# A change to a kernel

A Trainium2 kernel in raw Bass. Each change is traced through the code before it is run; then its result is given, and at the end why.

## The inputs

The reference program's inputs, by name, type and shape:

~~~text
x: float32 [12500, 32]
src: int32 [412500]
dst: int32 [412500]
edge_type_86: int32 [412500]
L0_gnn_attn_w: float32 [64]
L1_gnn_weight: float32 [16, 32, 32]
L1_gnn_w_comp: float32 [86, 16]
L1_gnn_self_loop_weight: float32 [32, 32]
L1_gnn_A1_w: float32 [32, 32]
L1_gnn_A1_b: float32 [32]
L1_gnn_A2_w: float32 [32, 32]
L1_gnn_A2_b: float32 [32]
L1_gnn_rel_emb: float32 [86, 32]
~~~

## The kernel

This version passes the check below. Parts that the changes do not touch are left out, as marked.

~~~python
from contextlib import ExitStack
import concourse.bass as bass
from concourse import mybir
fp32 = mybir.dt.float32
bf16 = mybir.dt.bfloat16
fp16 = mybir.dt.float16
fp32r = mybir.dt.float32r
u32 = mybir.dt.uint32
ALU = mybir.AluOpType
ACT = mybir.ActivationFunctionType
AX = mybir.AxisListType
P = 128
N, D, E = 12500, 32, 412500
RELS, BASES = 86, 16
J = 98
NP = P * J
K = 62
GROUPS = 52
T = K * GROUPS
EP = P * T
EB = 512
NEB = EP // EB
SB = 14
SH = SB // 2
# ... lines 25 to 27 left out
KT = T - GROUPS1 * K1
NE = 2
KG = K1 - NE
NB = 4
QUADS = GROUPS // NB
F0 = D + 1
W0 = D + 2
R8 = 8
NS = 16
RP = -(-RELS // R8)
SLOTS = RP * R8
X1 = R8
Y = D + 1
M1 = X1 + Y
W1 = M1 + R8 * D
STORED = (RP - 1) * W1 + M1 + (RELS - (RP - 1) * R8) * D
S1 = Y + 1
CN = S1 + SLOTS
CHUNKS = 7
TB = 3
JQ = J // CHUNKS
WC = RELS * D + CN
PB = 512 // D
BIG = 1.0e38
FAR = 4.0e6
SLOPE = 0.01
S0, H0 = 0, 1
PC, BATCH, PARTS0, PARTS1 = 18, 4, 2, 3
AHEAD0 = 6
KP = K - PC
LOWS, HIGHS, TALL = 8, 13, 2
FP = D + 1
COLS0 = (GROUPS - NB) * PC
BATCHES0 = COLS0 // BATCH
HT = HIGHS + HIGHS % 2
TAIL0 = 6
EPS = 1e-5
assert 2 * (GROUPS - NB + 1) == J and PB == 2 * R8 and CN % 2 == 0 and GROUPS1 % 2 == 0 and 0 < KT < K1
assert J == LOWS * (HIGHS - 1) + TALL and COLS0 % BATCH == 0 and 2 * BATCH <= PC - AHEAD0 + 1 and HIGHS <= NS
assert E <= EP and T * (P - 1) < E and N <= NP and EP % EB == 0 and J % SB == 0
class Order:
    def __init__(self, engine, sem):
        self.engine, self.sem, self.count = engine, sem, 0
    def done(self, ins):
        ins.then_inc(self.sem, 1)
        self.count += 1
        self.engine.wait_ge(self.sem, self.count)
def build(nc, x, src, dst, etype, attn_w, weight, w_comp, self_w, a1_w, a1_b, a2_w, a2_b, rel_emb, out):
    def dram(name, shape, dt=fp32):
        return nc.dram_tensor(name, shape, dt, kind="Internal").ap()
    src_d = dram("src_padded", (EP, 1), u32)
# ... lines 79 to 82 left out
    end_d = dram("end_of_partition", (1 + P,))
    feat0_d = dram("layer0_rows", (NP, F0))
    sdst_d = dram("dst_scores", (NP, 1))
    z0_d = dram("dst_score_at_starts", (EP, 1))
# ... lines 87 to 89 left out
    z1_d = dram("y_in_h_at_starts", (EP, Y))
    codes_d = dram("codes_of_built", (P, 3 * GROUPS1 * NE), fp16)
    r1_d = dram("layer1_scans", (EP, 2 * D))
    with ExitStack() as ctx:
        def sb(name, shape, dt=fp32):
            return ctx.enter_context(nc.sbuf_tensor(name, shape, dt))
        def rounded(name, shape, of, at):
            return nc.alloc_sbuf_tensor_at(name, shape, fp32r, offset=nc.lookup_mloc(of).addr + 4 * at)
        def sem(name):
            return ctx.enter_context(nc.semaphore(name))
# ... lines 100 to 104 left out
        ZW = K * Y // 2 + 1
# ... lines 106 to 138 left out
        ylast = sb("last_y_in_h", [P, Y])
        code_u = sb("code_u", [P, PC], u32)
        high_u = sb("high_u", [P, PC], u32)
        code = sb("code", [P, 2, PC], fp16)
        identh = sb("identity_h", [P, P], fp16)
        lowid_u = sb("low_id_u", [P, LOWS], u32)
        lowid = sb("low_id", [P, LOWS])
        rel_u = sb("slot_u", [P, NS], u32)
        slots = sb("slot", [P, NS])
        neglow = sb("minus_low_id", [P, LOWS])
        unit = one[:, 12:13]
        rel = sb("relation_of_edge", [P, 2, K1], u32)
# ... lines 151 to 154 left out
        LOW = 25800
        AW = LOW + T
        arena = sb("arena", [P, AW])
        sdst_e = arena[:, LOW:AW]
        def view(at, shape, dt=None):
            n = 1
            for s in shape:
                n *= s
            assert at + n <= AW
            v = arena[:, at:at + n]
            if dt is not None:
                v = v.bitcast(dt)
                shape = shape[:-1] + [shape[-1] * (2 if dt == bf16 else 1)]
            if len(shape) == 2:
                v = v.rearrange("p (a b) -> p a b", b=shape[1])
            if len(shape) == 3:
                v = v.rearrange("p (a b c) -> p a b c", b=shape[1], c=shape[2])
            return v
        place_at = [0]
        def take(shape, dt=None):
            v = view(place_at[0], shape, dt)
            n = 1
            for size in shape:
                n *= size
            place_at[0] += n
            return v
        srci, eti, dsti, dstf = (view(i * T, [T], dt) for i, dt in enumerate((u32, u32, u32, None)))
        samples = view(4 * T, [NEB])
        junk = sdst_e[:, 0:T]
        coded = sdst_e[:, 2400:2400 + 3 * GROUPS1 * NE // 2 + 1].bitcast(fp16)[:, 0:3 * GROUPS1 * NE]
        coded_n, coded_h = (coded[:, i * GROUPS1 * NE:(i + 1) * GROUPS1 * NE] for i in range(2))
        coded_r = coded[:, 2 * GROUPS1 * NE:3 * GROUPS1 * NE].rearrange("p (g e) -> p g e", e=NE)
        blocks = view(0, [SB, EB])
        le = view(SB * EB, [SH, EB])
        par = view(4 * T + NEB, [T], u32)
        sq0 = sdst_e[:, 0:J * D].rearrange("p (j c) -> p j c", c=D)
        rowi = eti
        z0 = view(0, [T])
        place_at[0] = 0
        g0_from_top = view(LOW - NB * K * F0, [NB, K, F0])
        g0 = [g0_from_top[:, NB - 1 - b, :, :] for b in range(NB)]
        feat0 = agg[:, :, :].rearrange("p j c -> p (j c)")[:, 0:J * F0].rearrange("p (j c) -> p j c", c=F0)
        r0 = take([K, W0])
        r0t = take([D + 1, K + 1])
# ... lines 199 to 204 left out
        m0 = take([2, K + 1])
        place_at[0] = -(-place_at[0] // 8) * 8
        onehot = [rounded(f"onehot{i}", [P, LOWS, BATCH * P], arena, place_at[0] + i * LOWS * BATCH * P)
                  for i in range(2)]
        place_at[0] += 2 * LOWS * BATCH * P
        HEAD = TALL * FP * HT + (TAIL0 - TALL) * FP * (HIGHS - 1)
        TAILS = (LOWS - TAIL0) * FP * (HIGHS - 1)
        heads = [rounded("part_high", [P, HEAD], shared, 0), rounded("part_low", [P, HEAD], h, 0)]
        tails = [rounded(f"part_tail{i}", [P, TAILS], arena, place_at[0] + i * TAILS) for i in range(PARTS0)]
        place_at[0] += PARTS0 * TAILS
        assert place_at[0] <= LOW - NB * K * F0 and HEAD <= WC and HEAD <= J * D and TAILS % 8 == 0
        def part_tall(i):
            return heads[i][:, 0:TALL * FP * HT].rearrange("p (a c b) -> p a c b", a=TALL, c=FP)
        def part_wide(i):
            return heads[i][:, TALL * FP * HT:HEAD].rearrange("p (a c b) -> p a c b", a=TAIL0 - TALL, c=FP)
        def part_tail(i):
            return tails[i][:, :].rearrange("p (a c b) -> p a c b", a=LOWS - TAIL0, c=FP)
        def part_of_low(i, a):
            if a < TALL:
                return part_tall(i)[:, a, :, :]
            if a < TAIL0:
                return part_wide(i)[:, a - TALL, :, :]
            return part_tail(i)[:, a - TAIL0, :, :]
        spare0 = agg[:, :, :].rearrange("p j c -> p (j c)")
        picked = [spare0[:, i * HIGHS * FP:(i + 1) * HIGHS * FP].rearrange("p (c a) -> p c a", c=FP) for i in range(2)]
        spare0 = spare0[:, 2 * HIGHS * FP:]
        high0 = [spare0[:, i * PC * HIGHS:(i + 1) * PC * HIGHS].rearrange("p (k a) -> p k a", a=HIGHS) for i in range(2)]
        spare0 = spare0[:, 2 * PC * HIGHS:]
        ct = spare0[:, 0:3 * P]
        cy, cn, cd, cf = (spare0[:, lo * P:hi * P] for lo, hi in ((3, 4), (4, 5), (5, 7), (7, 8)))
        tab = agg[:, :, :].rearrange("p j c -> p (j c)")[:, 0:J * F0].rearrange("p (j c) -> p j c", c=F0)
        tb = view(0, [TB, RP, W1])
        place_at[0] = TB * RP * W1
        hsp = take([J + 1, P], bf16)
        hT = take([TB, P], bf16)
        of_built = take([3 * GROUPS1 * NE // 2 + 1]).bitcast(fp16)
        code_n, high_n, code_r = (of_built[:, i * GROUPS1 * NE:(i + 1) * GROUPS1 * NE].rearrange(
            "p (g e) -> p g e", e=NE) for i in range(3))
        table1 = [take([J, D // 2], bf16)]
        centered = zeros[:, 0:JQ * D].rearrange("p (j c) -> p j c", c=D)
        squares = zeros[:, JQ * D:2 * JQ * D].rearrange("p (j c) -> p j c", c=D)
        place_at[0] = 0
        g1 = take([2, K1, W1])
        at, tiles = 0, []
        for a, b in ((K1, Y), (K1, 2 * D), (D, K1 + 1), (Y, K1 + 1), (D, KT + 1), (Y, KT + 1)):
            tiles.append(shared[:, at:at + a * b].rearrange("p (a b) -> p a b", b=b))
            at += a * b
        z1, r1, r1t, contx, r1t_tail, contx_tail = tiles
        after_tiles = at
        lg = take([K1])
# ... lines 255 to 257 left out
        LW = Y + R8
        pr = spare[:, 0:K1 * LW].rearrange("p (k c) -> p k c", c=LW)
        ct1 = spare[:, K1 * LW:K1 * LW + 2 * P]
        cn1 = spare[:, K1 * LW + 2 * P:K1 * LW + 3 * P]
        sums1 = view(0, [J, 2 * D])
        place_at[0] = 0
        def part(region, shape, dt=None):
            n, at = shape[-1], place_at[0]
            if len(shape) == 2:
                n *= shape[0]
            if dt is not None:
                n //= 2
            place_at[0] += n
            v = region[:, at:at + n]
            v = v if dt is None else v.bitcast(dt)
            return v if len(shape) == 1 else v.rearrange("p (a b) -> p a b", b=shape[1])
        built = agg[:, :, :].rearrange("p j c -> p (j c)")
        wbas = part(built, [BASES * D])[0:D, :]
# ... lines 276 to 284 left out
        high1 = part(built, [NE, NS])
        place_at[0] = K1 * LW + 3 * P
        table1.append(part(spare, [J, D], bf16))
        place_at[0] = after_tiles
        table1.append(part(shared, [J, D], bf16))
        onehot1 = part(shared, [LOWS, NE * P], bf16)
        xTs = view(J * 2 * D, [2, JQ * P])[0:D, :, :]
        ps = ctx.enter_context(nc.psum_tensor("ps", [P, 8, 512], fp32))
        counted = ps[:, 6:8, :].rearrange("p b c -> p (b c)")[:, 0:NEB]
# ... lines 294 to 298 left out
        b0t = by_column[:, 0:D * (K + 1)].rearrange("p (c k) -> p c k", k=K + 1)
        assert D * (K + 1) <= 4 * 512
        codes = ps[:, 4, 0:BATCH * P // 2].bitcast(fp16)
        neg0p, slope0 = (ps[:, 5, i * K:(i + 1) * K] for i in range(2))
        sum0 = ps[:, 5, 2 * K:3 * K + 1]
# ... lines 304 to 315 left out
        found1 = [ps[:, i, 0:HIGHS * D] for i in (2, 4, 5)[0:NE]]
        codes_n = ps[:, 3, 0:NE * P // 2].bitcast(fp16)
        codes_r = ps[:, 3, NE * P // 2:NE * P].bitcast(fp16)
        xTp = ps[0:D, 3, 0:P]
        coefp = ps[:, 3, P:P + NE * (BASES + Y)].rearrange("p (e c) -> p e c", c=BASES + Y)
# ... lines 321 to 348 left out
        s_var = sem("s_var")
        s_std = sem("s_std")
        s_sdst = sem("s_sdst")
        s_sdst_d = sem("s_sdst_d")
        s_feat0 = sem("s_feat0")
        s_feat0_d = sem("s_feat0_d")
        s_zero_d = sem("s_zero_d")
        s_zero1_d = sem("s_zero1_d")
        s_z0_d = sem("s_z0_d")
        s_z0 = sem("s_z0")
        s_z0p = sem("s_z0p")
        s_y0init = sem("s_y0init")
        s_idx_first = sem("s_idx_first")
        s_idx0 = [sem(f"s_idx0_{i}") for i in range(NB)]
        s_g0 = [sem(f"s_g0_{i}") for i in range(NB)]
        s_g0_free = sem("s_g0_free")
        s_tab = sem("s_tab")
        s_parts0 = sem("s_parts0")
        s_code = sem("s_code")
        s_codes = sem("s_codes")
        s_onehot = sem("s_onehot")
        s_found = sem("s_found")
        s_picked = sem("s_picked")
        s_d0 = sem("s_d0")
        s_x0 = sem("s_x0")
        s_sde = sem("s_sde")
        s_scan0 = sem("s_scan0")
        s_r0 = sem("s_r0")
        s_r0_d = [sem(f"s_r0_d{i}") for i in range(NB)]
        s_r0_free = sem("s_r0_free")
        s_cin = sem("s_cin")
        s_ct = sem("s_ct")
        s_cd = sem("s_cd")
        s_cx = sem("s_cx")
        s_cback = sem("s_cback")
        s_cb = sem("s_cb")
        s_crow = sem("s_crow")
        s_ce = sem("s_ce")
        s_cex = sem("s_cex")
        s_cfix = sem("s_cfix")
        s_cfix_d = sem("s_cfix_d")
        s_src_d = sem("s_src_d")
        s_wparts = sem("s_wparts")
# ... lines 392 to 444 left out
        STEP = 2 * TB
        ready = [0] + list(range(TB + 1, J - 1, STEP)) + [J]
        PARTS = len(ready) - 1
        part_of = [q for q in range(PARTS) for _ in range(ready[q], ready[q + 1])]
        cols = [0] + [r - 1 for r in ready[1:-1]] + [J]
        assert all(c % TB == 0 for c in cols[:-1]) and max(b - a for a, b in zip(ready, ready[1:])) <= JQ
        AHEAD = 2 * JQ
        ZEROED = 16 * (GROUPS + J // 2)
        INDEX, START = 10, 10
# ... lines 454 to 457 left out
        def sums_landed(q):
            return 16 * (ready[q + 1] - ready[q] + JQ)
        def edges(ap, lo, hi):
            return ap[lo * T:hi * T].rearrange("(p t) -> p t", t=T)
        def nodes(ap, lo, hi):
            return ap[lo * J:hi * J, :].rearrange("(p j) c -> p j c", j=J)
        def flat(ap):
            return ap.rearrange("p c k -> p (c k)")
        def by_edge(ap):
            return ap[:, :, 1:].rearrange("p c k -> p k c")
        def spread(ap, shape):
            return ap.unsqueeze(len(ap.shape)).to_broadcast(shape)
        block = ctx.enter_context(nc.Block())
        @block.sync
# ... lines 472 to 480 left out
            def load_edges(tile, ap, landed):
                ap = ap.bitcast(u32)
                for lo, hi in cuts:
                    sp.dma_start(tile[lo:hi, :], edges(ap, lo, hi)).then_inc(landed, 16)
                sp.dma_start(tile[whole:P, 0:e_rest],
                             ap[whole * T:E].rearrange("(p t) -> p t", p=1)).then_inc(landed, 16)
# ... lines 487 to 549 left out
            def store0(b, g, turn):
                sp.wait_ge(s_r0, g + 1)
                if g + NB < GROUPS:
                    sp.dma_start(idx[:, b, :], src_c[:, bass.ds((g + NB) * K, K)]).then_inc(s_idx0[b], 16)
                sp.dma_start(r0_c[:, bass.ds(g * K, K), :], r0).then_inc(s_r0_d[b], 16)
                sp.wait_ge(s_r0_d[b], 16 * turn)
                sp.sem_inc(s_r0_free, 1)
                sp.dma_start(z1_h[:, bass.ds(g * 2, 2), :], zeros[:, 0:K * Y // 2].unsqueeze(1).to_broadcast([P, 2, K * Y // 2])) \
                    .then_inc(s_zero1_d, 16)
            t_j = table_d.rearrange("(p j r) c -> p j (r c)", j=J, r=RP)
            def clear_unused(g):
                sp.dma_start(t_j[:, bass.ds(g * 2, 2), STORED:RP * W1],
                             zeros[:, 0:RP * W1 - STORED].unsqueeze(1).to_broadcast([P, 2, RP * W1 - STORED])) \
                    .then_inc(s_zero1_d, 16)
# ... lines 564 to 574 left out
            def store_table(b, n):
                sp.wait_ge(s_ev_act, 6 * n + 12)
                sp.wait_ge(s_ev_dve, 3 * n + 6)
                sp.dma_start(t_j[:, bass.ds(n, 1), 0:STORED].rearrange("p a c -> p (a c)"),
                             tb[:, b, :, :].rearrange("p r c -> p (r c)")[:, 0:STORED]).then_inc(s_tb[b], 16)
# ... lines 580 to 600 left out
            def load1(at, k=K1):
                sp.dma_start(z1[:, 0:k, :], z1_c[:, bass.ds(at, k), :]).then_inc(s_z1, 16)
            def load_rel(b, at, k=K1):
                sp.dma_start(rel[:, b, 0:k], rel_c[:, bass.ds(at, k)]).then_inc(s_rel[b], 16)
            def store1(b, g, turn, k=K1):
                sp.wait_ge(s_r1, g + 1)
                sp.dma_start(r1_c[:, bass.ds(g * K1, k), :], r1[:, 0:k, :]).then_inc(s_r1_d[b], 16)
                sp.wait_ge(s_r1_d[b], 16 * turn)
                sp.sem_inc(s_r1_free, 1)
# ... lines 610 to 651 left out
        def _(pool):
            def gather(tile, table, index, done):
                pool.indirect_dma_start(tile, None, table, bass.IndirectOffsetOnAxis(ap=index, axis=0)) \
                    .then_inc(done, 16)
            pool.iota(nid_u[:, :], [[1, J]], base=0, channel_multiplier=J).then_inc(s_pool_init, 1)
            pool.iota(cbase_u[:, :], [[0, 1]], base=0, channel_multiplier=T).then_inc(s_pool_init, 1)
            pool.iota(rel_u[:, :], [[1, NS]], base=0, channel_multiplier=0).then_inc(s_pool_init, 1)
            pool.iota(lowid_u[:, :], [[P, LOWS]], base=0, channel_multiplier=1).then_inc(s_pool_init, 1)
            pool.memset(ident[:, :], 0.0).then_inc(s_pool_init, 1)
            pool.wait_ge(s_pool_init, 5)
# ... lines 662 to 664 left out
            def first0(b, lo=0, hi=K):
                pool.wait_ge(s_idx_first, 1)
                for k in range(lo, hi):
                    gather(g0[b][:, k, :], feat0_d, idx[:, b, k:k + 1], s_g0[b])
# ... lines 669 to 676 left out
            for j in range(J):
                if j % SH == 0 and j >= SB:
                    pool.wait_ge(s_blk_used, j // SH - 1)
                gather(blocks[:, j % SB, :], dst_b, kblk[:, j:j + 1], s_blk[j // SH % 2])
# ... lines 681 to 683 left out
            def score_at_start(j):
                pool.indirect_dma_start(z0_d, bass.IndirectOffsetOnAxis(ap=scat[:, j:j + 1], axis=0),
                                        small[:, j:j + 1], None, bounds_check=EP - 1, oob_is_err=False) \
                    .then_inc(s_z0_d, 16)
# ... lines 688 to 701 left out
            def fix(rows, width, all_stored, groups, turn):
                pool.wait_ge(all_stored, groups + 1)
                gather(crow[:, 0:width], rows, cedge_u[:, 0:1], s_crow)
                pool.wait_ge(s_cfix, turn)
                pool.indirect_dma_start(rows, bass.IndirectOffsetOnAxis(ap=cedge_u[:, 0:1], axis=0),
                                        cfix[:, 0:width], None).then_inc(s_cfix_d, 16)
                pool.wait_ge(s_cfix_d, 16 * turn)
# ... lines 709 to 720 left out
            for b in range(2):
                pool.wait_ge(s_idx1[b], 16)
                pool.wait_ge(s_g1_free, b + 1)
                for k in range(KG):
                    if b == 0 and k == TB * RP:
                        pool.wait_ge(s_table1, 1)
                    gather(g1[:, b, k, :], table_d, idx[:, b, k:k + 1], s_g1[b])
# ... lines 728 to 745 left out
        def _(act):
# ... lines 747 to 750 left out
                act.wait_ge(s_var, i + 1)
                act.activation(rstd[:, at], small[:, at], ACT.Sqrt).then_inc(s_std, 1)
            act.wait_ge(s_in, 8 * 16)
            act.activation(dstf, dsti, ACT.Copy).then_inc(s_dstf, 1)
            act.wait_ge(s_pool_init, 6)
            act.activation(identb[:, :], ident[:, :], ACT.Copy).then_inc(s_identb, 1)
            act.wait_ge(s_wps, 1)
            per = 5
            for q in range(0, D, per):
                n = min(per, D - q)
                act.activation(wall[0:D, 0:RELS * D].rearrange("i (r o) -> i o r", o=D)[:, q:q + n, :],
                               ps[0:D, q // per, 0:n * RELS].rearrange("i (o r) -> i o r", r=RELS),
                               ACT.Copy).then_inc(s_wrel, 1)
            act.activation(wall[:, RELS * D:RELS * D + Y], ps[0:D + 1, 6, 3 * RELS:3 * RELS + Y], ACT.Copy)
            act.activation(wall[:, RELS * D + S1:RELS * D + S1 + RELS], ps[0:D + 1, 6, 2 * RELS:3 * RELS], ACT.Copy).then_inc(s_wrel, 1)
            act.wait_ge(s_wrel, 8)
            act.wait_ge(s_w, 112)
            act.activation(rest, wall[:, :], ACT.Copy).then_inc(s_wrel, 1)
            act.wait_ge(s_wparts, 1)
            act.wait_ge(s_z0, 16)
            act.activation(z0p, z0, ACT.Copy).then_inc(s_z0p, 1)
            def soft0(g, u):
                b = u % 2
                act.wait_ge(s_d0, g + 1)
                act.activation(x0b, d0[:, K:2 * K], ACT.Exp)
                act.activation(x0x[:, :, 1:K + 1], d0[:, 0:K].unsqueeze(1).to_broadcast([P, D + 1, K]), ACT.Exp) \
                    .then_inc(s_x0, 1)
                act.wait_ge(s_r0_free, g + 1)
                act.activation(r0[:, :, D + 1], m0[:, b, 1:K + 1], ACT.Copy)
                act.wait_ge(s_scan0, g + 1)
                act.activation(r0[:, :, 0:D + 1], by_edge(r0t), ACT.Copy).then_inc(s_r0, 1)
            for it in range(0, QUADS - 1):
                for u in range(NB):
                    soft0(NB * it + u, u)
            for u in range(NB):
                soft0(GROUPS - NB + u, u)
            act.wait_ge(s_cd, 1)
            act.activation(cd[0:D + 1, :], cd[0:D + 1, :], ACT.Exp).then_inc(s_cx, 1)
            act.wait_ge(s_ce, 1)
            act.activation(one[:, 9:11], one[:, 9:11], ACT.Exp).then_inc(s_cex, 1)
            def root(c):
                at = slice(ready[c], ready[c + 1])
                act.wait_ge(s_sqrt_in, 1 + c)
                act.activation(rstd[:, at], small[:, at], ACT.Sqrt).then_inc(s_sqrt, 1)
            root(0)
            act.sem_inc(s_ev_act, 6)
            def take_transposed(b):
                act.activation(hT[:, b, :], ps[:, 7, 0:2 * P], ACT.Copy).then_inc(s_hT, 1)
            act.wait_ge(s_tp, 1)
            take_transposed(0)
            def slot(n, b):
                act.wait_ge(s_tp, n + 2)
                act.wait_ge(s_pnode, n + 1)
                take_transposed((b + 1) % TB)
                act.wait_ge(s_tb_free, n + 1)
                for q in (0, 2, 4):
                    act.wait_ge(s_pbank, 6 * n + q + 1)
                    act.activation(tb[:, b, 2 * q:2 * q + 2, M1:W1], ps[:, q, :].rearrange("p (r c) -> p r c", r=2),
                                   ACT.Copy).then_inc(s_ev_act, 1)
                act.wait_ge(s_pnode, n + 2)
                act.activation(tb[:, b, :, X1:X1 + D], h[:, bass.ds(n, 1), :].to_broadcast([P, RP, D]),
                               ACT.Copy).then_inc(s_ev_act, 1)
                act.activation(tb[:, b, :, 0:X1], ps[:, 6, S1:CN].rearrange("p (r a) -> p r a", a=R8),
                               ACT.Copy).then_inc(s_ev_act, 1)
                act.activation(yhat[:, bass.ds(n, 1), :].rearrange("p a c -> p (a c)"), ps[:, 6, 0:Y],
                               ACT.Copy).then_inc(s_ev_act, 1)
            for c in range(PARTS):
                if c == 1:
# ... lines 819 to 827 left out
            def relation(b, turn, k=K1):
                act.wait_ge(s_rel[b], 16 * turn)
                act.activation(relp[b][:, 0:k], rel[:, b, 0:k], ACT.Copy)
            def y_starts(g, k=K1, same=contx, y=zp):
                act.activation(same[:, :, 1:], cont[:, bass.ds(g * K1, k)].unsqueeze(1).to_broadcast([P, Y, k]),
                               ACT.Copy)
                act.activation(y[:, :, 0], ylast[:, :], ACT.Copy)
                act.wait_ge(s_z1, 16 * (g + 1))
                act.activation(by_edge(y), z1[:, 0:k, :], ACT.Copy).then_inc(s_zp, 1)
            def flat_e(ap):
                return ap.rearrange("p e c -> p (e c)")
            def choose(g):
                act.wait_ge(s_spelled, g + 1)
                if g > 0:
                    act.wait_ge(s_found1, NE * g)
                for a in range(LOWS):
                    act.activation(onehot1[:, a, :], codes_n, ACT.Square, bias=neglow[:, a:a + 1])
                act.activation(flat_e(which_r), codes_r[0:RELS, :], ACT.Square, bias=neglow[0:RELS, 0:1]).then_inc(s_hot, 1)
                act.wait_ge(s_hot, 2 * g + 1)
                act.activation(onehot1, onehot1, ACT.Relu, scale=-1.0, bias=unit)
                act.activation(flat_e(which_r), flat_e(which_r), ACT.Relu, scale=-1.0, bias=unit[0:RELS, :]).then_inc(s_hot, 1)
            def fill(g):
                for e in range(NE):
                    act.wait_ge(s_turned, NE * g + e + 1)
                    if NE * g + e > 0:
                        act.wait_ge(s_based, NE * g + e)
                    act.activation(xT, xTp, ACT.Copy).then_inc(s_xT, 1)
                act.wait_ge(s_based, NE * (g + 1))
                if g > 0:
                    act.wait_ge(s_built, g)
                act.activation(coef, coefp, ACT.Copy).then_inc(s_fill, 1)
            def edges1(g, b, turn, k=K1, scanned=r1t, k_next=K1, same=contx, y=zp):
                if g + 1 < GROUPS1:
# ... lines 861 to 863 left out
                act.wait_ge(s_r1_free, g + 1)
                act.activation(r1[:, 0:k, D:2 * D], g1[:, b, 0:k, X1:X1 + D], ACT.Copy).then_inc(s_self, 1)
                if turn is not None:
                    relation(1 - b, turn, k_next)
# ... lines 868 to 870 left out
                if turn is not None:
                    y_starts(g + 1, k_next, same, y)
                act.activation(r1[:, 0:k, 0:D], by_edge(scanned), ACT.Copy).then_inc(s_r1, 1)
            act.wait_ge(s_yl, 1)
            act.wait_ge(s_tb_free, J + TB - 1)
            relation(0, 1)
            y_starts(0)
            act.wait_ge(s_relw, 1)
            act.activation(wrel[:, BASES:BASES + Y], relp1, ACT.Copy).then_inc(s_wrel1, 1)
            choose(0)
            fill(0)
# ... lines 882 to 885 left out
            edges1(GROUPS1 - 1, 1, PAIRS1 + 1, k_next=KT, same=contx_tail, y=zp_tail)
            edges1(GROUPS1, 0, None, KT, r1t_tail)
            for q in range(J // JQ):
                act.wait_ge(s_xlast, q + 1)
                if q > 1:
                    act.wait_ge(s_curr, q - 1)
                act.activation(xTs[:, q % 2, :], xTsp, ACT.Copy).then_inc(s_xlastT, 1)
        @block.tensor
        def _(pe):
            pe.wait_ge(s_w, 112)
            pe.wait_ge(s_kblk, 1)
            bas = basis.rearrange("b (i o) -> b i o", o=D)
            for q in range(D):
                nc.tensor.matmul(ps[0:D, q // 5, q % 5 * RELS:(q % 5 + 1) * RELS], bas[:, :, q], comp_t[:, :],
                                 start=True, stop=True)
            nc.tensor.matmul(ps[0:D + 1, 6, 3 * RELS:3 * RELS + Y], a2b[:, :], a1b[:, :], start=True, stop=True)
            nc.tensor.matmul(ps[0:D + 1, 6, 2 * RELS:3 * RELS], a1b[:, :], rel_t[:, :], start=True, stop=True) \
                .then_inc(s_wps, 1)
            pe.wait_ge(s_pool_init, 6)
            def spell(n):
                pe.wait_ge(s_code, (n * BATCH + BATCH - 1) // PC + 1)
                for c in range(BATCH):
                    g, i = divmod(n * BATCH + c, PC)
                    ins = nc.tensor.transpose(codes[:, c * P:(c + 1) * P],
                                              code[:, g % 2, i:i + 1].to_broadcast([P, P]), identh[:, :])
                ins.then_inc(s_codes, 1)
            def find(col):
                n, c = col // BATCH, col % BATCH
                if col >= 2:
                    pe.wait_ge(s_picked, col - 1)
                for a in range(LOWS):
                    wide = HT if a < TALL else HIGHS - 1
                    for i in range(PARTS0):
                        ins = nc.tensor.matmul(found[col % 2][:, :, 0:wide], onehot[n % 2][:, a, c * P:(c + 1) * P],
                                               part_of_low(i, a), start=a == 0 and i == 0,
                                               stop=a == LOWS - 1 and i == PARTS0 - 1)
                ins.then_inc(s_found, 1)
            pe.wait_ge(s_wrel, 8)
            pe.wait_ge(s_parts0, 1)
            spell(0)
            for n in range(BATCHES0):
                pe.wait_ge(s_onehot, n + 1)
                if n + 1 < BATCHES0:
                    spell(n + 1)
                for c in range(BATCH):
                    find(n * BATCH + c)
            pe.wait_ge(s_cin, 1)
            for i in range(3):
                ins = nc.tensor.transpose(ps[0:D + 1, 0, i * P:(i + 1) * P], cin[:, i, :], ident[:, :])
            ins.then_inc(s_ct, 1)
            pe.wait_ge(s_cback, 1)
            nc.tensor.transpose(ps[:, 1, 0:D + 1], cn[0:D + 1, :], ident[0:D + 1, 0:D + 1])
            nc.tensor.transpose(ps[:, 1, D + 1:2 * D + 2], cy[0:D + 1, :], ident[0:D + 1, 0:D + 1]) \
                .then_inc(s_cb, 1)
            pe.wait_ge(s_h1, 1)
            pe.wait_ge(s_identb, 1)
            pe.wait_ge(s_wplaced, 9 * 16)
            def transpose_slot(n):
                parts = hsp[:, bass.ds(n, 1), :].rearrange("p a c -> p (a c)")
                for i in range(2):
                    ins = nc.tensor.matmul(ps[:, 7, i * P:(i + 1) * P], parts[:, i * P:(i + 1) * P], identb[:, :],
                                           start=True, stop=True)
                ins.then_inc(s_tp, 1)
            transpose_slot(0)
            pe.nop(nofuse=True).then_inc(s_pnode, 1)
            def slot(n, b):
                pe.wait_ge(s_hT, n + 1)
                pe.nop(nofuse=True)
# ... lines 954 to 978 left out
            def base(g):
# ... lines 980 to 984 left out
                for e in range(NE):
                    ins = nc.tensor.transpose(codes_r[:, e * P:(e + 1) * P],
                                              code_r[:, g, e:e + 1].to_broadcast([P, P]), identh[:, :])
                ins.then_inc(s_spelled, 1)
                pe.wait_ge(s_hot, 2 * g + 2)
                if g > 0:
                    pe.wait_ge(s_built, g)
                for e in range(NE):
                    for a in range(LOWS):
                        wide = HIGHS if a < TALL else HIGHS - 1
                        for i in range(PARTS1):
                            rows = table1[i][:, a:a + LOWS * (wide - 1) + 1:LOWS, :]
                            ins = nc.tensor.matmul(found1[e][:, 0:wide * D], onehot1[:, a, e * P:(e + 1) * P], rows,
                                                   start=a == 0 and i == 0, stop=a == LOWS - 1 and i == PARTS1 - 1)
                    ins.then_inc(s_found1, 1)
                for e in range(NE):
                    pe.wait_ge(s_xrow, NE * g + e + 1)
# ... lines 1002 to 1015 left out
            for i in range(2):
                ins = nc.tensor.transpose(ps[0:D, 0, i * P:(i + 1) * P], cin[:, i, 0:D], ident[:, :])
            ins.then_inc(s_ct, 1)
            pe.wait_ge(s_cback, 2)
            nc.tensor.transpose(ps[:, 1, 0:D], cn1[0:D, :], ident[0:D, 0:D]).then_inc(s_cb, 1)
            for q in range(J // JQ):
# ... lines 1022 to 1024 left out
                for j in range(JQ):
                    ins = nc.tensor.transpose(xTsp[:, j * P:(j + 1) * P], sums1[:, q * JQ + j, D:2 * D], ident[:, :])
                ins.then_inc(s_xlast, 1)
                pe.wait_ge(s_xlastT, q + 1)
                if q > 1:
                    pe.wait_ge(s_out, q - 1)
                for j in range(JQ):
                    ins = nc.tensor.matmul(selfp[q % 2][:, j, :], xTs[:, q % 2, j * P:(j + 1) * P], wself, start=True,
                                           stop=True)
                ins.then_inc(s_curr, 1)
        @block.vector
        def _(v):
# ... lines 1037 to 1051 left out
            v.tensor_copy(nid[:, :], nid_u[:, :])
            v.tensor_copy(lowid[:, :], lowid_u[:, :])
            done(v.tensor_copy(cbase, cbase_u[:, :]))
            roots = [0]
# ... lines 1056 to 1085 left out
            v.tensor_copy(idx[:, :, :].rearrange("p b k -> p (b k)"), srci[:, 0:NB * K]).then_inc(s_idx_first, 1)
            def weighted(half):
                w = wattn[:, half * D:(half + 1) * D].unsqueeze(1).to_broadcast([P, J, D])
                done(v.tensor_tensor(sq0, h0, w, ALU.mult))
# ... lines 1090 to 1099 left out
            def built_of(ap):
                return ap[:, 0:GROUPS1 * K1].rearrange("p (g k) -> p g k", k=K1)[:, :, KG:K1]
            v.tensor_copy(coded_r, built_of(eti))
            done(v.memset(built_of(par), 0))
# ... lines 1104 to 1112 left out
            done(v.tensor_copy(n_of.bitcast(u32), r_of))
            done(v.tensor_scalar(a_of.bitcast(u32), n_of.bitcast(u32), LOWS - 1, None, ALU.bitwise_and))
            done(v.tensor_scalar(n_of.bitcast(u32), n_of.bitcast(u32), 3, None, ALU.logical_shift_right))
            v.tensor_copy(coded_h, n_of.bitcast(u32))
            v.scalar_tensor_tensor(out=coded_n, in0=a_of.bitcast(u32), scalar=float(P), in1=q_of, op0=ALU.mult,
                                   op1=ALU.add)
            v.memset(unit, 1.0)
            v.tensor_scalar(neglow[:, :], lowid[:, :], -1.0, None, ALU.mult).then_inc(s_coded, 1)
            v.wait_ge(s_coded, 1)
            done(v.tensor_copy(nidp, nid[:, :]))
# ... lines 1123 to 1129 left out
            v.wait_ge(s_dstf, 1)
            v.tensor_tensor(cont[:, 1:T], dstf[:, 1:T], dstf[:, 0:T - 1], ALU.is_equal)
            v.wait_ge(s_codes_d, 16)
            done(v.tensor_scalar(junk, dstf, dstf[:, 0:1], None, ALU.is_equal, ALU.add, accum_out=cnt))
            v.wait_ge(s_prev, 16)
            done(v.tensor_tensor(cont[:, 0:1], dstf[:, 0:1], prev, ALU.is_equal))
            v.tensor_scalar(full, cnt, float(T), None, ALU.is_equal)
            done(v.tensor_tensor(cedge, cbase, cnt, ALU.add))
            v.tensor_tensor(thr, full, cont[:, 0:1], ALU.mult)
            done(v.tensor_scalar(cedge_u[:, :], cedge, -1.0, None, ALU.add))
            for q in range(J // SH):
                v.wait_ge(s_blk[q % 2], 16 * SH * (q // 2 + 1))
                at, half = slice(q * SH, (q + 1) * SH), q % 2 * SH
                v.tensor_tensor(le, blocks[:, half:half + SH, :], spread(nidp[:, at], [P, SH, EB]), ALU.is_le) \
                    .then_inc(s_blk_used, 1)
                v.wait_ge(s_blk_used, q + 1)
# ... lines 1146 to 1149 left out
            def starts(at):
                done(v.tensor_tensor(nonempty[:, at], start[:, at], end[:, at], ALU.is_lt))
                done(v.tensor_scalar(kcnt[:, at], nonempty[:, at], -FAR, FAR, ALU.mult, ALU.add))
                v.tensor_tensor(scat[:, at], start[:, at], kcnt[:, at], ALU.add).then_inc(s_nodeidx, 1)
# ... lines 1154 to 1175 left out
            def landed0(g):
                return 16 * (K + KP * (g // NB))
            def scores0(g):
                u, b, at = g % NB, g % 2, bass.ds(g * K, K)
# ... lines 1180 to 1192 left out
            def weigh0(g):
                v.wait_ge(s_x0, g + 1)
                v.tensor_tensor(by_edge(b0t), g0[g % NB][:, :, H0:H0 + D], spread(x0b, [P, K, D]), ALU.mult) \
                    .then_inc(s_g0_free, 1)
                v.wait_ge(s_g0_free, g + 3)
            def scan0(g):
                if g > 0:
                    v.wait_ge(s_r0, g)
                v.tensor_tensor_scan(r0t[:, D, :], x0x[:, D, :], sum0, 0.0, ALU.mult, ALU.add)
                v.tensor_tensor_scan(flat(r0t[:, 0:D, :]), flat(x0x[:, 0:D, :]), flat(b0t), 0.0, ALU.mult, ALU.add) \
                    .then_inc(s_scan0, 1)
                v.wait_ge(s_scan0, g + 1)
            def take_codes(g):
                v.wait_ge(s_idx0[g % NB], 16 * (g // NB))
                of = idx[:, g % NB, KP:K]
                done(v.tensor_scalar(code_u[:, :], of, LOWS * P - 1, None, ALU.bitwise_and))
                v.tensor_copy(code[:, g % 2, :], code_u[:, :]).then_inc(s_code, 1)
                done(v.tensor_scalar(high_u[:, :], of, 10, None, ALU.logical_shift_right))
                done(v.tensor_tensor(high0[g % 2], spread(high_u[:, :], [P, PC, HIGHS]),
                                     slots[:, 0:HIGHS].unsqueeze(1).to_broadcast([P, PC, HIGHS]), ALU.is_equal))
            def mark(n, lows):
                v.wait_ge(s_codes, n + 1)
                for a in lows:
                    ins = v.tensor_scalar(onehot[n % 2][:, a, :], codes, lowid[:, a:a + 1], None, ALU.is_equal)
                if lows[-1] == LOWS - 1:
                    ins.then_inc(s_onehot, 1)
            def pick(g, i):
                col = (g - NB) * PC + i
                v.wait_ge(s_found, col + 1)
                v.tensor_tensor(picked[col % 2], found[col % 2][:, :, 0:HIGHS],
                                high0[g % 2][:, i, :].unsqueeze(1).to_broadcast([P, FP, HIGHS]),
                                ALU.mult).then_inc(s_picked, 1)
                v.wait_ge(s_picked, col + 1)
                done(v.tensor_reduce(g0[g % NB][:, KP + i, 0:FP], picked[col % 2],
                                     AX.X, ALU.add))
            scores0(0)
            weigh0(0)
            scan0(0)
            v.wait_ge(s_tab, 16)
            tab_low = tab[:, 0:LOWS * (HIGHS - 1), 0:FP].rearrange("p (b a) c -> p a c b", a=LOWS)
            tab_tall = tab[:, 0:LOWS * (HIGHS - 1), 0:FP].rearrange("p (b a) c -> p a c b", a=LOWS)[:, 0:TALL, :, :]
            tab_last = tab[:, LOWS * (HIGHS - 1):J, 0:FP]
            for i in range(PARTS0):
                corner = part_tall(i)[:, :, :, HIGHS - 1]
                pieces = ((part_tall(i)[:, :, :, 0:HIGHS - 1], tab_tall), (part_wide(i), tab_low[:, TALL:TAIL0, :, :]),
                          (part_tail(i), tab_low[:, TAIL0:LOWS, :, :]), (corner, tab_last))
                done(v.tensor_copy(part_tall(i)[:, :, :, HIGHS], zeros[:, 0:TALL * FP].rearrange("p (a c) -> p a c", a=TALL)))
                for to, of in pieces:
                    ins = v.tensor_copy(to, of)
                done(ins)
                if i < PARTS0 - 1:
                    for to, of in pieces:
                        ins = v.tensor_tensor(of, of, to.bitcast(fp32), ALU.subtract)
                    done(ins)
            v.tensor_copy(identh[:, :], ident[:, :]).then_inc(s_parts0, 1)
            take_codes(NB)
            mark(0, range(LOWS))
            per = LOWS // BATCH
            for g in range(1, GROUPS):
                to = g + NB - 1
                more = to < GROUPS
                scores0(g)
                for i in range(PC if more else 0):
                    n, c = divmod((to - NB) * PC + i, BATCH)
                    if i == AHEAD0 and to + 1 < GROUPS:
                        take_codes(to + 1)
                    if n + 1 < BATCHES0:
                        mark(n + 1, range(c * per, (c + 1) * per))
                    pick(to, i)
                    if i == 0:
                        weigh0(g)
                    if i == 1:
                        scan0(g)
                if not more:
                    weigh0(g)
                    scan0(g)
            F, C = D + 1, P - 1
            v.tensor_copy(cin[:, 0, :], r0t[:, :, K])
            v.tensor_copy(cin[:, 1, :], m0[:, 1, K:K + 1].to_broadcast([P, F]))
            v.tensor_scalar(cin[:, 2, :], thr.to_broadcast([P, F]), BIG, -BIG, ALU.mult, ALU.add).then_inc(s_cin, 1)
            v.tensor_scalar(cneg, cont[:, 0:1], BIG, -BIG, ALU.mult, ALU.add)
            v.memset(cd[0:F, :], 0.0)
            v.memset(cy[0:F, 0:1], -BIG)
            v.memset(cn[0:F, 0:1], 0.0)
            v.wait_ge(s_ct, 1)
            done(v.tensor_copy(ct[0:F, :], ps[0:F, 0, 0:3 * P]))
            sums, maxs, negs = (ct[0:F, i * P:i * P + C] for i in range(3))
            done(v.tensor_tensor_scan(cy[0:F, 1:P], negs, maxs, -BIG, ALU.add, ALU.max))
# ... lines 1281 to 1302 left out
            def finish(q):
# ... lines 1304 to 1312 left out
                blocks8 = hsp[:, at, :].rearrange("p j (a c) -> p j a c", c=D)
                def place(first, copies, part):
                    return v.tensor_copy(blocks8[:, :, first:first + copies, :],
                                         part.unsqueeze(2).to_broadcast([P, count, copies, D]))
                done(place(0, 3, h[:, at, :]))
# ... lines 1318 to 1325 left out
            def slot(n, b):
                v.wait_ge(s_tb_free, n + 1)
                for q in (1, 3, 5):
                    wide = min(PB, RELS - q * PB) * D
                    v.wait_ge(s_pbank, 6 * n + q + 1)
                    if wide == PB * D:
                        to, of = tb[:, b, 2 * q:2 * q + 2, M1:W1], ps[:, q, :].rearrange("p (r c) -> p r c", r=2)
                    else:
                        to, of = tb[:, b, 2 * q, M1:M1 + wide], ps[:, q, 0:wide]
                    v.tensor_copy(to, of).then_inc(s_ev_dve, 1)
# ... lines 1336 to 1365 left out
            def masks(g):
                done(v.tensor_tensor(high1[:, :, 0:HIGHS], slots[:, 0:HIGHS].unsqueeze(1).to_broadcast([P, NE, HIGHS]),
                                     spread(high_n[:, g, :], [P, NE, HIGHS]), ALU.is_equal))
            def pick_row(g, e):
                v.wait_ge(s_found1, NE * g + e + 1)
                done(v.tensor_tensor(picked1, found1[e].rearrange("p (a c) -> p a c", c=D),
                                     spread(high1[:, e, 0:HIGHS], [P, HIGHS, D]), ALU.mult))
                v.tensor_reduce(g1[:, g % 2, KG + e, X1:X1 + D], picked1.rearrange("p a c -> p c a"), AX.X, ALU.add) \
                    .then_inc(s_xrow, 1)
                v.wait_ge(s_xrow, NE * g + e + 1)
            def build_rows(g):
                v.wait_ge(s_fill, g + 1)
                done(v.tensor_tensor(by_rel, g1[:, g % 2, KG:K1, X1:M1], coef[:, :, BASES:BASES + Y], ALU.mult))
                v.tensor_reduce(g1[:, g % 2, KG:K1, 0], by_rel, AX.X, ALU.add)
                for e in range(NE):
                    done(v.tensor_tensor(by_base, based[e].rearrange("p (o b) -> p o b", b=BASES),
                                         coef[:, e, 0:BASES].unsqueeze(1).to_broadcast([P, D, BASES]), ALU.mult))
                    ins = v.tensor_reduce(g1[:, g % 2, KG + e, M1:M1 + D], by_base, AX.X, ALU.add)
                    if e < NE - 1:
                        done(ins)
                ins.then_inc(s_built, 1)
                v.wait_ge(s_built, g + 1)
            def messages(g, b, landed, k=K1, y=zp, same=contx, scanned=r1t):
# ... lines 1389 to 1454 left out
INPUTS = ["x", "src", "dst", "edge_type_86", "L0_gnn_attn_w", "L1_gnn_weight", "L1_gnn_w_comp",
          "L1_gnn_self_loop_weight", "L1_gnn_A1_w", "L1_gnn_A1_b", "L1_gnn_A2_w", "L1_gnn_A2_b", "L1_gnn_rel_emb"]
def kernel(**inputs):
# ... lines 1458 to 1462 left out
    for name in INPUTS:
        a = np.ascontiguousarray(inputs[name])
        arrays[f"in_{name}"] = a
        args.append(nc.dram_tensor(f"in_{name}", a.shape, mybir.dt.from_np(a.dtype), kind="ExternalInput").ap())
    args.append(nc.dram_tensor("out_0", (N, D), fp32, kind="ExternalOutput").ap())
# ... lines 1468 to 1471 left out
~~~

## The check

Each version is built for the chip and then run in the instruction-level simulator with its race detector on. The run must end, and the outputs must be finite and agree with the reference within bounds. A version can fail by a data race, a semaphore race, a deadlock, NaN or inf, wrong values, a read of memory that it has not written, or a refusal by the build. The simulator fills memory that was never written with NaN and refuses most reads of bytes that still belong to an earlier tile.

## Change 1, to the kernel above

~~~diff
--- before.py
+++ after.py
@@ -54,6 +54,7 @@
 S0, H0 = 0, 1
 PC, BATCH, PARTS0, PARTS1 = 18, 4, 2, 3
 AHEAD0 = 6
+LOWS_H = 4
 KP = K - PC
 LOWS, HIGHS, TALL = 8, 13, 2
 FP = D + 1
@@ -230,6 +231,11 @@
         spare0 = spare0[:, 2 * HIGHS * FP:]
         high0 = [spare0[:, i * PC * HIGHS:(i + 1) * PC * HIGHS].rearrange("p (k a) -> p k a", a=HIGHS) for i in range(2)]
         spare0 = spare0[:, 2 * PC * HIGHS:]
+        codes_s = [spare0[:, i * BATCH * P // 2:(i + 1) * BATCH * P // 2].bitcast(fp16) for i in range(2)]
+        spare0 = spare0[:, BATCH * P:]
+        marked = [view(place_at[0], [LOWS_H, BATCH * P // 2], bf16),
+                  spare0[:, 0:LOWS_H * BATCH * P // 2].bitcast(bf16).rearrange("p (a k) -> p a k", a=LOWS_H)]
+        assert place_at[0] + LOWS_H * BATCH * P // 2 <= LOW - NB * K * F0
         ct = spare0[:, 0:3 * P]
         cy, cn, cd, cf = (spare0[:, lo * P:hi * P] for lo, hi in ((3, 4), (4, 5), (5, 7), (7, 8)))
         tab = agg[:, :, :].rearrange("p j c -> p (j c)")[:, 0:J * F0].rearrange("p (j c) -> p j c", c=F0)
@@ -367,6 +373,8 @@
         s_code = sem("s_code")
         s_codes = sem("s_codes")
         s_onehot = sem("s_onehot")
+        s_marked = sem("s_marked")
+        s_codes_s = sem("s_codes_s")
         s_found = sem("s_found")
         s_picked = sem("s_picked")
         s_d0 = sem("s_d0")
@@ -769,16 +777,43 @@
             act.wait_ge(s_wparts, 1)
             act.wait_ge(s_z0, 16)
             act.activation(z0p, z0, ACT.Copy).then_inc(s_z0p, 1)
+            def keep_codes(n):
+                if n >= BATCHES0:
+                    return
+                act.wait_ge(s_codes, n + 1)
+                if n >= 2:
+                    act.wait_ge(s_marked, 2 * (n - 1))
+                act.activation(codes_s[n % 2], codes, ACT.Copy).then_inc(s_codes_s, 1)
+            def round_marks(n):
+                if n >= 2:
+                    act.wait_ge(s_found, BATCH * (n - 1))
+                for half in range(2):
+                    act.wait_ge(s_marked, 2 * n + half + 1)
+                    act.activation(onehot[n % 2][:, half * LOWS_H:(half + 1) * LOWS_H, :], marked[half], ACT.Copy) \
+                        .then_inc(s_onehot, 1)
+            def batches_begun(g):
+                return [n for n in range(BATCHES0 - 1) if (g - 1) * PC <= n * BATCH < g * PC]
             def soft0(g, u):
                 b = u % 2
+                begun = batches_begun(g)
                 act.wait_ge(s_d0, g + 1)
                 act.activation(x0b, d0[:, K:2 * K], ACT.Exp)
                 act.activation(x0x[:, :, 1:K + 1], d0[:, 0:K].unsqueeze(1).to_broadcast([P, D + 1, K]), ACT.Exp) \
                     .then_inc(s_x0, 1)
+                for n in begun[:2]:
+                    keep_codes(n + 2)
+                    round_marks(n + 1)
                 act.wait_ge(s_r0_free, g + 1)
                 act.activation(r0[:, :, D + 1], m0[:, b, 1:K + 1], ACT.Copy)
                 act.wait_ge(s_scan0, g + 1)
                 act.activation(r0[:, :, 0:D + 1], by_edge(r0t), ACT.Copy).then_inc(s_r0, 1)
+                if g == 0:
+                    keep_codes(0)
+                    keep_codes(1)
+                    round_marks(0)
+                for n in begun[2:]:
+                    keep_codes(n + 2)
+                    round_marks(n + 1)
             for it in range(0, QUADS - 1):
                 for u in range(NB):
                     soft0(NB * it + u, u)
@@ -904,6 +939,8 @@
             pe.wait_ge(s_pool_init, 6)
             def spell(n):
                 pe.wait_ge(s_code, (n * BATCH + BATCH - 1) // PC + 1)
+                if n >= 1:
+                    pe.wait_ge(s_codes_s, n)
                 for c in range(BATCH):
                     g, i = divmod(n * BATCH + c, PC)
                     ins = nc.tensor.transpose(codes[:, c * P:(c + 1) * P],
@@ -923,12 +960,13 @@
             pe.wait_ge(s_wrel, 8)
             pe.wait_ge(s_parts0, 1)
             spell(0)
+            spell(1)
             for n in range(BATCHES0):
-                pe.wait_ge(s_onehot, n + 1)
-                if n + 1 < BATCHES0:
-                    spell(n + 1)
+                pe.wait_ge(s_onehot, 2 * (n + 1))
                 for c in range(BATCH):
                     find(n * BATCH + c)
+                    if c == 0 and n + 2 < BATCHES0:
+                        spell(n + 2)
             pe.wait_ge(s_cin, 1)
             for i in range(3):
                 ins = nc.tensor.transpose(ps[0:D + 1, 0, i * P:(i + 1) * P], cin[:, i, :], ident[:, :])
@@ -1211,11 +1249,14 @@
                 done(v.tensor_tensor(high0[g % 2], spread(high_u[:, :], [P, PC, HIGHS]),
                                      slots[:, 0:HIGHS].unsqueeze(1).to_broadcast([P, PC, HIGHS]), ALU.is_equal))
             def mark(n, lows):
-                v.wait_ge(s_codes, n + 1)
+                half = lows[0] // LOWS_H
+                v.wait_ge(s_codes_s, n + 1)
+                if n >= 1 and lows[0] % LOWS_H == 0:
+                    v.wait_ge(s_onehot, 2 * (n - 1) + half + 1)
                 for a in lows:
-                    ins = v.tensor_scalar(onehot[n % 2][:, a, :], codes, lowid[:, a:a + 1], None, ALU.is_equal)
-                if lows[-1] == LOWS - 1:
-                    ins.then_inc(s_onehot, 1)
+                    ins = v.tensor_scalar(marked[half][:, a % LOWS_H, :], codes_s[n % 2], lowid[:, a:a + 1], None, ALU.is_equal)
+                if lows[-1] % LOWS_H == LOWS_H - 1:
+                    ins.then_inc(s_marked, 1)
             def pick(g, i):
                 col = (g - NB) * PC + i
                 v.wait_ge(s_found, col + 1)
@@ -1246,8 +1287,9 @@
                     done(ins)
             v.tensor_copy(identh[:, :], ident[:, :]).then_inc(s_parts0, 1)
             take_codes(NB)
-            mark(0, range(LOWS))
-            per = LOWS // BATCH
+            for half in range(2):
+                mark(0, range(half * LOWS_H, (half + 1) * LOWS_H))
+            per = 2 * LOWS // BATCH
             for g in range(1, GROUPS):
                 to = g + NB - 1
                 more = to < GROUPS
@@ -1256,7 +1298,7 @@
                     n, c = divmod((to - NB) * PC + i, BATCH)
                     if i == AHEAD0 and to + 1 < GROUPS:
                         take_codes(to + 1)
-                    if n + 1 < BATCHES0:
+                    if c < 2 and n + 1 < BATCHES0:
                         mark(n + 1, range(c * per, (c + 1) * per))
                     pick(to, i)
                     if i == 0:
~~~

### Trace

**Step 1. The hunks.**
- Constants: `LOWS_H = 4`.
- Buffers: two fp16 `codes_s` tiles and `marked[1]` in `spare0` (the `agg` region), `marked[0]` in the arena at `place_at[0]`, and an assert on its end.
- Semaphores: `s_marked`, `s_codes_s`.
- ScalarE: `keep_codes` copies `codes` (PSUM bank 4) to `codes_s[n % 2]`. `round_marks` copies `marked[half]` to `onehot[n % 2]`. Both are placed in `soft0`, two batches before the `r0` copies and the rest after.
- TensorE: `spell(n)` waits on `s_codes_s`. `spell(1)` is issued early and `spell(n + 2)` follows the first `find` of batch n. The batch wait becomes `s_onehot >= 2 * (n + 1)`.
- VectorE: `mark` reads `codes_s`, writes `marked[half]` and increments `s_marked` per half. `per` becomes 4, used only when `c < 2`.

**Step 2. Numbers.** `COLS0` = 48 * 18 = 864, `BATCHES0` = 216. Column `(to - NB) * PC + i` with `to = g + 3` is `(g - 1) * 18 + i`. Batch n covers columns 4n to 4n+3. The halves of batch n+1 are marked at columns 4n and 4n+1.

**Step 3. Do the new tiles fit and miss live data?** In `spare0`: 2 * 13 * 33 = 858, 2 * 18 * 13 = 468, `codes_s` 2 * 256 = 512 and `marked[1]` 4 * 256 = 1024. The end is 2862 words, below the 3234 words that `feat0` already takes from `agg`. `ct` now starts at 1838 and its family takes 1024 words, ending at the same 2862, over `marked[1]`, after the batches are finished. `tab` covers these bytes earlier. The first write to `codes_s` waits on `s_codes`, which follows `pe.wait_ge(s_parts0, 1)`, incremented after VectorE's copies and subtracts of `tab`. That closes it. The arena sum needs takes in left-out lines and cannot be formed; the assert guards it.

**Step 4. Operands.** ScalarE reads fp16 from PSUM at an aligned address, which the Trainium skill's PSUM page allows, and writes SBUF. VectorE reads fp16 SBUF and writes bf16 0 or 1, both exact. The codes are integers up to 1023, exact in fp16. `onehot` is still written through its fp32r name, now by ScalarE. No fault here.

**Step 5. Startup.** In `soft0(0)`, `batches_begun(0)` is empty, so `r0` is copied and `s_r0` = 1. SP's `store0` for g = 0 then loads `idx` for group 4, so `take_codes(4)`, which waits `s_idx0[0] >= 16`, passes. PE runs `spell(0)`; ACT `keep_codes(0)` gives `s_codes_s` = 1; PE `spell(1)` follows and `keep_codes(1)` gives 2. VectorE marks both halves (`s_marked` = 2) and `round_marks(0)` gives `s_onehot` = 2. No cycle arises.

**Step 6. Buffer reuse.** `mark(1)` half 0 waits `s_onehot >= 1`, half 1 waits 2: ScalarE has finished reading the matching `marked`. `keep_codes(2)` waits `s_marked >= 2`, so `codes_s[0]` is free. `round_marks(2)` waits `s_found >= 4`, so `onehot[0]` has been used. `spell(n)` waits `s_codes_s >= n`, so bank 4 has been read. These reuses are ordered.

**Step 7. Group g = 1.** `batches_begun(1)` = [0, 1, 2, 3, 4]. Before `r0`, ACT does `keep_codes(2)`, `round_marks(1)`, `keep_codes(3)`, `round_marks(2)`. The last needs `s_marked` 5 and 6, from `mark(2)` at columns 4 and 5, that is i = 4 and 5. VectorE reaches those without a new `idx` load: `weigh0(1)` at i = 0 needs `s_x0` = 2, already given, and `scan0(1)` at i = 1 needs `s_r0` >= 1. ACT then copies `r0`, giving `s_r0` = 2. SP loads group 5's `idx`, and `take_codes(5)` at i = 6 passes. The rest of `begun`, up to `round_marks(5)`, needs marks at i = 16 and 17. No later ACT work blocks them.

**Step 8. Is code lookahead enough for `spell(n + 2)`?** It needs codes through column 4n+11, before `find(4n + 1)`. Codes for the next group appear before the pick of column 18G+6. The spell first needs them when 4n >= 18G+7, when `find` through column 4n has already been issued. VectorE can therefore reach `take_codes`. This wait closes.

**Step 9. Group g = 2, with the marks no longer starting at i = 0.** `batches_begun(2)` takes 18 <= 4n < 36, hence [5, 6, 7, 8]. Batch 5 begins at column 20 (i = 2), batch 6 at column 24 (i = 6). ACT has to do four calls before `r0`:
- `keep_codes(7)`: `spell(7)` follows `find(20)`; reachable.
- `round_marks(6)`: needs marks at i = 2, 3; reachable. `s_onehot` becomes 14.
- `keep_codes(8)`: `spell(8)` follows `find(24)`, which needs `s_picked >= 23`, given by the picks through column 22; its code wait is 35 // 18 + 1 = 2, already met. Reachable.
- `round_marks(7)`: `s_found >= 24` is met, then `act.wait_ge(s_marked, 2 * n + half + 1)` needs 15.

The fifteenth increment comes from `mark(7)` half 0 at column 24, i = 6.

**Step 10. Can VectorE reach that mark?** At i = 6 with `to` = 5, `if i == AHEAD0 and to + 1 < GROUPS: take_codes(to + 1)` comes before the `mark` line. `take_codes(6)` begins with `v.wait_ge(s_idx0[g % NB], 16 * (g // NB))`, namely `s_idx0[2] >= 16`. The first four groups' indices came from VectorE's copy under `s_idx_first`. Group 6's load is in `store0` with g = 2, behind `sp.wait_ge(s_r0, g + 1)`, which is 3. The third `s_r0` increment is on the last `r0` copy of `soft0(2)`, placed after `round_marks(7)`.

The cycle is:
- VectorE waits `s_idx0[2]` for SP's load.
- SP waits `s_r0 >= 3` for ScalarE.
- ScalarE waits `s_marked >= 15` for VectorE.

`s_marked` stands at 14: batches 0 to 6, two each. Each queue executes its own waits in order, so none can go round. In the old code ScalarE's `r0` copy had no wait on marks, so this edge is new.

**Step 11. Could left-out lines break it?** The SP loop around `store0` is left out, but the `idx` load is printed inside `store0` behind the `s_r0` wait. The count 16 * (6 // 4) = 16 matches exactly one such load. `scores0` is partly left out; extra waits there cannot release the cycle.

**Step 12. Later places.** At g = 3, batches start at column 36 (i = 0) and the second at i = 4, as in g = 1, so the fault recurs with even g. The last batch, 215, is rounded from n = 214 in `soft0(48)`: 846 <= 856 < 864. Its `keep_codes(216)` returns at once. Nothing there precedes the cycle.

**Step 13. Weighing.** Races, operand rules and stale data showed nothing in the printed lines. The three-engine cycle at g = 2, i = 6 does not depend on timing, as every schedule meets it. The forecast is that the run stops in a deadlock during the third group of layer 0.

Verdict before the run: it deadlocks (chance of passing: 3 in 100).

### Result

The version deadlocked.

~~~text
DeadlockException: Deadlock detected!
simulate(): machine quiescent with 48 timeline(s) still parked — deadlock:
  core 0 I-144: parked on SemWait { wait: SyncWait { sync_type: semaphore, id: 161, ant_name: Some("s_r0"), wait_mode: sem_ge_imm, wait_value: Some(3), wait_reg: None }, receive_overhead_ns: 0 }
  core 0 I-20469: parked on SemWait { wait: SyncWait { sync_type: semaphore, id: 153, ant_name: Some("s_marked"), wait_mode: sem_ge_imm, wait_value: Some(15), wait_reg: None }, receive_overhead_ns: 8 }
  core 0 I-29157: parked on SemWait { wait: SyncWait { sync_type: semaphore, id: 156, ant_name: Some("s_picked"), wait_mode: sem_ge_imm, wait_value: Some(25), wait_reg: None }, receive_overhead_ns: 29 }
[cut]
~~~

## Trying a fix

Steps 9 and 10 found this fault. The printed lines match: SP waits `s_r0` 3 in `store0(2)`, ScalarE waits `s_marked` 15 in `round_marks(7)`, and TensorE waits `s_picked` 25 in `find(26)`, stopped behind VectorE. The message is cut before VectorE's `s_idx0[2]` line. Before `r0`, only marks below `AHEAD0` may be awaited.

~~~diff
--- before.py
+++ after.py
@@ -797,9 +797,10 @@
                 b = u % 2
                 begun = batches_begun(g)
+                early = len([n for n in begun if n * BATCH + 1 < (g - 1) * PC + AHEAD0])
                 act.wait_ge(s_d0, g + 1)
                 act.activation(x0b, d0[:, K:2 * K], ACT.Exp)
                 act.activation(x0x[:, :, 1:K + 1], d0[:, 0:K].unsqueeze(1).to_broadcast([P, D + 1, K]), ACT.Exp) \
                     .then_inc(s_x0, 1)
-                for n in begun[:2]:
+                for n in begun[:early]:
                     keep_codes(n + 2)
                     round_marks(n + 1)
@@ -812,5 +813,5 @@
                     keep_codes(1)
                     round_marks(0)
-                for n in begun[2:]:
+                for n in begun[early:]:
                     keep_codes(n + 2)
                     round_marks(n + 1)
~~~

Odd groups keep two early batches, with marks through i = 5. Even groups keep one, with marks at i = 2 and 3; the batch at i = 6 follows the `r0` copy, so the index load can go out. That copy needs only `scan0` at i = 1 and the preceding store. Batch order and every semaphore count stay unchanged. The remaining risk is a race or an ordering fault in left-out lines that the deadlock hid. Chance of passing: 86 in 100.

The patched version passed the check.

The pass confirms that the cycle is gone. The patch cures it and gives up the second early batch in even groups 2 to 48; the patched version was not run on a chip. "Before `r0`, only marks below `AHEAD0` may be awaited" is too strict for g = 48, which has no `take_codes`. "That copy needs only `scan0`" is false: the early batches' marks, through i = 5 in odd groups 1 to 47, precede it too. Group 0 and the groups after 48 begin no batch, so they keep none early.

## Why change 1 failed

ScalarE may wait ahead of its `r0` copy only for work that VectorE reaches without the index load that this copy releases; the rule follows from in-order queues and the wait on `s_r0` in `store0`. Before the change VectorE wrote `onehot` itself, so the copy waited for no mark. A chip would hang too: the Trainium skill's page on debugging hangs names unsatisfiable semaphore waits as a cause (not run).

The trace in hindsight. The forecast was right, and steps 9 and 10 decided it. Step 12 is false where it says "the fault recurs with even g": at g = 48, `to` is 51 and `to + 1 < GROUPS` is 52 < 52, so no `take_codes` stands there; the pattern holds for even g from 2 to 46. Step 3 could not form the arena sum and leaned on the assert; the build went through. Step 11 rested on left-out lines; the deadlock bears it out, and nothing left out broke the cycle. The patched version's pass agrees with the trace's finding no race in the printed lines.

To carry over. When a copy on an in-order engine gains waits on work of another engine, check for every alignment of the batches to the groups, not only the first group, whether that work sits behind a prefetch that the copy's own later increment releases.
